# A change to a kernel

A Trainium2 kernel in Tile. Each change is traced through the code before it is run; then its result is given, and at the end why.

## The inputs

The reference program's inputs, by name, type and shape:

~~~text
x: float32 [8, 256, 256]
ctx_1024: float32 [8, 120, 256]
g_xattn: float32 [1]
g_ffn: float32 [1]
L0_xattn_w_q: float32 [256, 1024]
L0_xattn_w_kv: float32 [256, 2048]
L0_xattn_w_out: float32 [1024, 256]
L0_xattn_b_out: float32 [256]
L0_ffn_W1: float32 [8, 1024, 256]
L0_ffn_W2: float32 [8, 256, 1024]
L0_ffn_Wr: float32 [8, 256]
~~~

## The kernel

This version passes the check below.

~~~python
from contextlib import ExitStack
import concourse.bass as bass
import concourse.tile as tile
from concourse import mybir
from concourse.bass import ds, ts
from concourse.masks import make_identity
from concourse._compat import with_exitstack
F32 = mybir.dt.float32
AF = mybir.ActivationFunctionType
ALU = mybir.AluOpType
AX = mybir.AxisListType
P = 128
B, N, D = 8, 256, 256
M = 120
HEADS, DH = 16, 64
INNER = HEADS * DH
E, DFF = 8, 1024
T = B * N
NBLK = T // P
GB = 4
GT = GB * P
NG = NBLK // GB
DC = D // P
IC = INNER // P
FC = DFF // P
LN_EPS = 1e-5
QK_SCALE = DH**-0.5
@with_exitstack
def tile_gated_xattn_moe(
    ctx: ExitStack,
    tc: tile.TileContext,
    x: bass.AP,
    ctxT: bass.AP,
    g_xattn: bass.AP,
    g_ffn: bass.AP,
    w_q: bass.AP,
    w_kv: bass.AP,
    w_out: bass.AP,
    b_out: bass.AP,
    w1T: bass.AP,
    w2T: bass.AP,
    wrT: bass.AP,
    out: bass.AP,
):
    nc = tc.nc
    const = ctx.enter_context(tc.tile_pool(name="const", bufs=1))
    small = ctx.enter_context(tc.tile_pool(name="small", bufs=3))
    wexp = ctx.enter_context(tc.tile_pool(name="wexp", bufs=2))
    ps_big = ctx.enter_context(
        tc.tile_pool(name="ps_big", bufs=2, space=bass.MemoryType.PSUM)
    )
    ps_tr = ctx.enter_context(
        tc.tile_pool(name="ps_tr", bufs=2, space=bass.MemoryType.PSUM)
    )
    ps_mm = ctx.enter_context(
        tc.tile_pool(name="ps_mm", bufs=2, space=bass.MemoryType.PSUM)
    )
    ident = const.tile([P, P], F32, name="ident")
    make_identity(nc, ident)
    eps_t = const.tile([P, 1], F32, name="eps_t")
    nc.vector.memset(eps_t, LN_EPS)
    rank = const.tile([P, E], F32, name="rank")
    for e in range(E):
        nc.vector.memset(rank[:, e : e + 1], float(E - e))
    x_sb = const.tile([P, NBLK, D], F32, name="x_sb")
    x_v = x.rearrange("(n p) d -> p n d", p=P)
    xn2T = const.tile([P, DC, T], F32, name="xn2T")
    gate = const.tile([P, NBLK, E], F32, name="gate")
    wr_sb = const.tile([P, DC, E], F32, name="wr_sb")
    tg = const.tile([P, 2], F32, name="tg")
    bias_sb = const.tile([P, D], F32, name="bias_sb")
    def layer_norm_stats(blocks, tag):
        n = len(blocks)
        st = small.tile([P, n, nc.vector.BN_STATS_DIM], F32, tag="st", name=f"st_{tag}")
        mv = small.tile([P, n, nc.vector.BN_AGGR_DIM], F32, tag="mv", name=f"mv_{tag}", bufs=5)
        for i, blk in enumerate(blocks):
            nc.vector.bn_stats(st[:, i, :], x_sb[:, blk, :])
            nc.vector.bn_aggr(mv[:, i, :], st[:, i, :])
        sd = small.tile([P, n], F32, tag="sd", name=f"sd_{tag}")
        nc.scalar.activation(sd, mv[:, :, 1], AF.Sqrt, bias=eps_t)
        rstd = small.tile([P, n], F32, tag="rstd", name=f"rstd_{tag}", bufs=5)
        nc.vector.reciprocal(rstd, sd)
        return mv, rstd
    def layer_norm_T(dst, blocks, mv, rstd, pool, tag):
        trs = [
            ps_tr.tile([P, GB, P], F32, tag="tr", name=f"lnT_{tag}_{c}") for c in range(DC)
        ]
        for i, blk in enumerate(blocks):
            xn = pool.tile([P, D], F32, tag="xn", name=f"xn_{tag}_{i}")
            nc.vector.tensor_scalar(
                xn, x_sb[:, blk, :], mv[:, i, 0:1], rstd[:, i : i + 1],
                ALU.subtract, ALU.mult,
            )
            for c in range(DC):
                nc.tensor.transpose(trs[c][:, i, :], xn[:, ts(c, P)], ident)
        for c in range(DC):
            nc.vector.tensor_copy(dst[:, c, :], trs[c].rearrange("p n t -> p (n t)"))
    def router(g):
        pl = ps_mm.tile([P, 512], F32, tag="mm", name=f"pl_{g}")
        lg = pl[:, : GB * E].rearrange("p (n e) -> p n e", e=E)
        for i in range(GB):
            for c in range(DC):
                nc.tensor.matmul(
                    lg[:, i, :],
                    lhsT=xn2T[:, c, ts(g * GB + i, P)],
                    rhs=wr_sb[:, c, :],
                    start=(c == 0),
                    stop=(c == DC - 1),
                )
        def t3(tag):
            return small.tile([P, GB, E], F32, tag=tag, name=f"{tag}_{g}")
        def t2(tag):
            return small.tile([P, GB], F32, tag=tag, name=f"{tag}_{g}")
        def wide(t):
            return t.unsqueeze(2).to_broadcast([P, GB, E])
        rank3 = rank.unsqueeze(1).to_broadcast([P, GB, E])
        def pick(p, which):
            m = t2(f"m{which}")
            nc.vector.tensor_reduce(m, p, AX.X, ALU.max)
            sc = t3(f"sc{which}")
            nc.vector.tensor_tensor(sc, p, wide(m), ALU.is_equal)
            nc.vector.tensor_tensor(sc, sc, rank3, ALU.mult)
            s = t2(f"s{which}")
            nc.vector.tensor_reduce(s, sc, AX.X, ALU.max)
            oh = t3(f"oh{which}")
            nc.vector.tensor_tensor(oh, sc, wide(s), ALU.is_equal)
            return m, oh
        lmax = t2("lmax")
        nc.vector.tensor_reduce(lmax, lg, AX.X, ALU.max)
        p = t3("p")
        nc.vector.tensor_tensor(p, lg, wide(lmax), ALU.subtract)
        nc.scalar.activation(p, p, AF.Exp)
        m1, oh1 = pick(p, 1)
        p2 = t3("p2")
        nc.vector.tensor_scalar(p2, oh1, -2.0, None, ALU.mult)
        nc.vector.tensor_tensor(p2, p2, p, ALU.add)
        m2, oh2 = pick(p2, 2)
        den = t2("den")
        nc.vector.tensor_tensor(den, m1, m2, ALU.add)
        rden = t2("rden")
        nc.vector.reciprocal(rden, den)
        nc.vector.tensor_scalar(rden, rden, tg[:, 1:2], None, ALU.mult)
        nc.vector.tensor_tensor(oh1, oh1, oh2, ALU.add)
        nc.vector.tensor_tensor(oh1, oh1, p, ALU.mult)
        nc.vector.tensor_tensor(gate[:, ts(g, GB), :], oh1, wide(rden), ALU.mult)
    experts = {}
    def load_expert(e):
        w1 = wexp.tile([P, DC, DFF], F32, tag="w1", name=f"w1_{e}")
        nc.sync.dma_start(w1, w1T[e].rearrange("(c p) f -> p c f", p=P))
        w2 = wexp.tile([P, FC, D], F32, tag="w2", name=f"w2_{e}")
        nc.sync.dma_start(w2, w2T[e].rearrange("(c p) d -> p c d", p=P))
        experts[e] = (w1, w2)
    with tc.tile_pool(name="wattn", bufs=1) as wattn, tc.tile_pool(
        name="attn", bufs=2
    ) as ap:
        wq_sb = wattn.tile([P, DC, INNER], F32, name="wq_sb")
        wkv_sb = wattn.tile([P, DC, 2 * INNER], F32, name="wkv_sb")
        wo_sb = wattn.tile([P, IC, D], F32, name="wo_sb")
        ctxT_sb = wattn.tile([P, DC, B * M], F32, name="ctxT_sb")
        ctx_v = ctxT.rearrange("(c p) t -> p c t", p=P)
        wkv_v = w_kv.rearrange("(c p) f -> p c f", p=P)
        for g in range(NG):
            nc.sync.dma_start(x_sb[:, ts(g, GB), :], x_v[:, ts(g, GB), :])
        nc.scalar.dma_start(ctxT_sb, ctx_v)
        nc.scalar.dma_start(wkv_sb[:, :, :INNER], wkv_v[:, :, :INNER])
        nc.sync.dma_start(wq_sb, w_q.rearrange("(c p) f -> p c f", p=P))
        nc.scalar.dma_start(wkv_sb[:, :, INNER:], wkv_v[:, :, INNER:])
        for i, src in enumerate((g_xattn, g_ffn)):
            nc.gpsimd.dma_start(tg[:, i : i + 1], src.partition_broadcast(P))
        nc.gpsimd.dma_start(bias_sb, b_out.partition_broadcast(P))
        nc.sync.dma_start(wo_sb, w_out.rearrange("(c p) d -> p c d", p=P))
        nc.gpsimd.dma_start(wr_sb, wrT.rearrange("(c p) e -> p c e", p=P))
        load_expert(0)
        load_expert(1)
        ln1 = [
            layer_norm_stats(range(g * GB, (g + 1) * GB), f"a{g}") for g in range(NG)
        ]
        nc.scalar.activation(tg, tg, AF.Tanh)
        nc.vector.tensor_scalar(bias_sb, bias_sb, tg[:, 0:1], None, ALU.mult)
        MG = 2 * M
        def project(g):
            kT = ap.tile([P, IC, MG], F32, tag="kT", name=f"kT_{g}")
            for ci in range(0, IC, 2):
                pk = ps_mm.tile([P, 512], F32, tag="mm", name=f"pk_{g}_{ci}")
                for h in range(2):
                    for c in range(DC):
                        nc.tensor.matmul(
                            pk[:, ts(h, MG)],
                            lhsT=wkv_sb[:, c, ts(ci + h, P)],
                            rhs=ctxT_sb[:, c, ts(g, MG)],
                            start=(c == 0),
                            stop=(c == DC - 1),
                        )
                nc.vector.tensor_copy(
                    kT[:, ci : ci + 2, :].rearrange("p c m -> p (c m)"), pk[:, : 2 * MG]
                )
            vs = []
            for b in (2 * g, 2 * g + 1):
                v = ap.tile([M, INNER], F32, tag="v", name=f"v_{b}", bufs=3)
                for j in range(2):
                    pv = ps_mm.tile([P, 512], F32, tag="mm", name=f"pv_{b}_{j}")
                    for c in range(DC):
                        nc.tensor.matmul(
                            pv[:M, :],
                            lhsT=ctxT_sb[:, c, ts(b, M)],
                            rhs=wkv_sb[:, c, ds(INNER + j * 512, 512)],
                            start=(c == 0),
                            stop=(c == DC - 1),
                        )
                    nc.scalar.copy(v[:, ts(j, 512)], pv[:M, :])
                vs.append(v)
            xnT = ap.tile([P, DC, GT], F32, tag="xnT", name=f"xnT_{g}", bufs=1)
            layer_norm_T(xnT, range(g * GB, (g + 1) * GB), *ln1[g], ap, f"a{g}")
            nc.gpsimd.tensor_tensor(
                x_sb[:, ts(g, GB), :],
                x_sb[:, ts(g, GB), :],
                bias_sb.unsqueeze(1).to_broadcast([P, GB, D]),
                ALU.add,
            )
            qT = ap.tile([P, IC, GT], F32, tag="qT", name=f"qT_{g}", bufs=1)
            for ci in range(IC):
                pq = ps_mm.tile([P, 512], F32, tag="mm", name=f"pq_{g}_{ci}")
                for c in range(DC):
                    nc.tensor.matmul(
                        pq,
                        lhsT=wq_sb[:, c, ts(ci, P)],
                        rhs=xnT[:, c, :],
                        start=(c == 0),
                        stop=(c == DC - 1),
                    )
                nc.scalar.copy(qT[:, ci, :], pq)
            return qT, kT, vs
        def scores(u, qT, kT):
            b, o, nb = u
            bg = b % 2
            psc = ps_big.tile([P, 2, 512], F32, tag="big", name=f"psc_{b}_{o}_{nb}")
            for i in range(4):
                for j in range(2):
                    nc.tensor.matmul(
                        psc[:, j, ts(i, M)],
                        lhsT=qT[ts(j, DH), 4 * o + i, ds(bg * N + nb * P, P)],
                        rhs=kT[ts(j, DH), 4 * o + i, ts(bg, M)],
                        start=True,
                        stop=True,
                    )
            s4 = psc[:, :, : 4 * M].rearrange("p j (i m) -> p j i m", m=M)
            mx = small.tile([P, 8], F32, tag="mx", name=f"mx_{b}_{o}_{nb}")
            nc.vector.tensor_reduce(
                mx.rearrange("p (j i) -> p j i", i=4), s4, AX.X, ALU.max
            )
            pr = ap.tile([P, 8, M], F32, tag="pr", name=f"pr_{b}_{o}_{nb}", bufs=3)
            nc.vector.tensor_tensor(
                pr.rearrange("p (j i) m -> p j i m", i=4),
                s4,
                mx.rearrange("p (j i) -> p j i", i=4)
                .unsqueeze(3)
                .to_broadcast([P, 2, 4, M]),
                ALU.subtract,
            )
            nc.scalar.activation(pr, pr, AF.Exp, scale=QK_SCALE)
            sm = small.tile([P, 8], F32, tag="sm", name=f"sm_{b}_{o}_{nb}")
            nc.vector.tensor_reduce(sm, pr, AX.X, ALU.add)
            nc.vector.reciprocal(sm, sm)
            nc.gpsimd.tensor_tensor(
                pr, pr, sm.unsqueeze(2).to_broadcast([P, 8, M]), ALU.mult
            )
            return pr
        live = {}
        def finish(u, pr, v):
            b, o, nb = u
            if nb == 0:
                live["pT"] = ap.tile([M, 8, N], F32, tag="pT", name=f"pT_{b}_{o}")
            pT = live["pT"]
            for j in range(2):
                tr = ps_tr.tile([P, GB, P], F32, tag="tr", name=f"tr_{b}_{o}_{nb}_{j}")
                for i in range(4):
                    nc.tensor.transpose(tr[:M, i, :], pr[:, 4 * j + i, :], ident)
                nc.scalar.copy(pT[:, ts(j, 4), ts(nb, P)], tr[:M, :, :])
            if nb == 0:
                return
            if o == 0:
                live["oT"] = ap.tile([P, IC, N], F32, tag="oT", name=f"oT_{b}")
            oT = live["oT"]
            for h in range(2):
                po = ps_mm.tile([P, 2, N], F32, tag="mm", name=f"po_{b}_{o}_{h}")
                for k in range(2):
                    i = 2 * h + k
                    for j in range(2):
                        nc.tensor.matmul(
                            po[ts(j, DH), k, :],
                            lhsT=v[:, ts(2 * (4 * o + i) + j, DH)],
                            rhs=pT[:, 4 * j + i, :],
                            start=True,
                            stop=True,
                        )
                nc.vector.tensor_copy(oT[:, ds(4 * o + 2 * h, 2), :], po)
            if o == 0:
                return
            pw = ps_mm.tile([P, 2, D], F32, tag="mm", name=f"pw_{b}")
            for k in range(2):
                for ci in range(IC):
                    nc.tensor.matmul(
                        pw[:, k, :],
                        lhsT=oT[:, ci, ts(k, P)],
                        rhs=wo_sb[:, ci, :],
                        start=(ci == 0),
                        stop=(ci == IC - 1),
                    )
            nc.vector.scalar_tensor_tensor(
                x_sb[:, ts(b, 2), :], pw, tg[:, 0:1], x_sb[:, ts(b, 2), :],
                ALU.mult, ALU.add,
            )
            if b % 2 == 1:
                g = b // 2
                blocks = range(g * GB, (g + 1) * GB)
                st = layer_norm_stats(blocks, f"f{g}")
                layer_norm_T(xn2T[:, :, ts(g, GT)], blocks, *st, ap, f"f{g}")
                router(g)
        pending = None
        for g in range(NG):
            qT, kT, vs = project(g)
            for b in (2 * g, 2 * g + 1):
                for o in range(2):
                    for nb in range(2):
                        u = (b, o, nb)
                        pr = scores(u, qT, kT)
                        if pending is not None:
                            finish(*pending)
                        pending = (u, pr, vs[b % 2])
        finish(*pending)
    out_v = out.rearrange("(n p) d -> p n d", p=P)
    with tc.tile_pool(name="ffn", bufs=2) as fp:
        def up(e, g):
            w1 = experts[e][0]
            hT = fp.tile([P, FC, GT], F32, tag="hT", name=f"hT_{e}_{g}")
            for f in range(0, FC, 2):
                ph = ps_big.tile([P, 2, 512], F32, tag="big", name=f"ph_{e}_{g}_{f}")
                for k in range(2):
                    for c in range(DC):
                        nc.tensor.matmul(
                            ph[:, k, :],
                            lhsT=w1[:, c, ts(f + k, P)],
                            rhs=xn2T[:, c, ts(g, GT)],
                            start=(c == 0),
                            stop=(c == DC - 1),
                        )
                nc.scalar.activation(hT[:, f : f + 2, :], ph, AF.Silu)
            return hT
        def down(e, g, hT):
            w2 = experts[e][1]
            for half in range(2):
                pool, tag = ((ps_mm, "mm"), (ps_tr, "tr"))[half]
                py = pool.tile([P, 2, D], F32, tag=tag, name=f"py_{e}_{g}_{half}")
                for k in range(2):
                    i = 2 * half + k
                    for f in range(FC):
                        nc.tensor.matmul(
                            py[:, k, :],
                            lhsT=hT[:, f, ts(i, P)],
                            rhs=w2[:, f, :],
                            start=(f == 0),
                            stop=(f == FC - 1),
                        )
                for k in range(2):
                    blk = g * GB + 2 * half + k
                    nc.vector.scalar_tensor_tensor(
                        x_sb[:, blk, :], py[:, k, :], gate[:, blk, e : e + 1],
                        x_sb[:, blk, :], ALU.mult, ALU.add,
                    )
            if e == E - 1:
                nc.sync.dma_start(out_v[:, ts(g, GB), :], x_sb[:, ts(g, GB), :])
        pending = None
        for e in range(E):
            for g in range(NG):
                hT = up(e, g)
                if pending is not None:
                    down(*pending)
                    if g == 0 and e + 1 < E:
                        load_expert(e + 1)
                pending = (e, g, hT)
        down(*pending)
def kernel(**inputs):
    import numpy as _np
    import concourse.bacc as _bacc
    import concourse.tile as _tile
    from concourse import mybir as _mybir
    from concourse.bass_utils import run_bass_kernel_spmd as _run
    a = {name: _np.asarray(v) for name, v in inputs.items()}
    laid_out = {
        "x": a["x"].reshape(T, D),
        "ctxT": a["ctx_1024"].reshape(B * M, D).transpose(1, 0),
        "g_xattn": a["g_xattn"],
        "g_ffn": a["g_ffn"],
        "w_q": a["L0_xattn_w_q"],
        "w_kv": a["L0_xattn_w_kv"],
        "w_out": a["L0_xattn_w_out"],
        "b_out": a["L0_xattn_b_out"],
        "w1T": a["L0_ffn_W1"].transpose(0, 2, 1),
        "w2T": a["L0_ffn_W2"].transpose(0, 2, 1),
        "wrT": a["L0_ffn_Wr"].transpose(1, 0),
    }
    nc = _bacc.Bacc("TRN2", target_bir_lowering=False, num_devices=1)
    arrays, args = {}, []
    for name, v in laid_out.items():
        v = _np.ascontiguousarray(v)
        arrays[f"in_{name}_dram"] = v
        args.append(
            nc.dram_tensor(
                f"in_{name}_dram", v.shape, _mybir.dt.from_np(v.dtype), kind="ExternalInput"
            ).ap()
        )
    args.append(
        nc.dram_tensor(
            "out_0_dram", (T, D), _mybir.dt.from_np(_np.dtype("float32")), kind="ExternalOutput"
        ).ap()
    )
    with _tile.TileContext(nc) as tc:
        tile_gated_xattn_moe(tc, *args)
    r = _run(nc, [arrays], core_ids=[0])
    return r.results[0]["out_0_dram"].reshape(B, N, D)
~~~

## The check

Each version is built for the chip and then run in the instruction-level simulator with its race detector on. The run must end, and the outputs must be finite and agree with the reference within bounds. A version can fail by a data race, a semaphore race, a deadlock, NaN or inf, wrong values, a read of memory that it has not written, or a refusal by the build. The simulator fills memory that was never written with NaN and refuses most reads of bytes that still belong to an earlier tile. Tile gives a tile its slot at its first write; tiles of one tag take their slots in the order in which the code first writes them, while other ready work may be reordered; a deadlock over slots is found when the kernel is built.

## Change 1, to the kernel above

~~~diff
--- before.py
+++ after.py
@@ -6,6 +6,7 @@
 from concourse.masks import make_identity
 from concourse._compat import with_exitstack
 F32 = mybir.dt.float32
+I32 = mybir.dt.int32
 AF = mybir.ActivationFunctionType
 ALU = mybir.AluOpType
 AX = mybir.AxisListType
@@ -23,6 +24,12 @@
 DC = D // P
 IC = INNER // P
 FC = DFF // P
+XW = 272
+XID = D + E
+LASTS = E
+FULLS = 2 * NBLK - 1
+SURE = FULLS - (E - 1)
+NOWHERE = E * T
 LN_EPS = 1e-5
 QK_SCALE = DH**-0.5
 @with_exitstack
@@ -45,7 +52,6 @@
     nc = tc.nc
     const = ctx.enter_context(tc.tile_pool(name="const", bufs=1))
     small = ctx.enter_context(tc.tile_pool(name="small", bufs=3))
-    wexp = ctx.enter_context(tc.tile_pool(name="wexp", bufs=2))
     ps_big = ctx.enter_context(
         tc.tile_pool(name="ps_big", bufs=2, space=bass.MemoryType.PSUM)
     )
@@ -55,6 +61,8 @@
     ps_mm = ctx.enter_context(
         tc.tile_pool(name="ps_mm", bufs=2, space=bass.MemoryType.PSUM)
     )
+    routed = tc.dram_tile([E * T + P, XW], F32, name="routed")
+    acc = tc.dram_tile([T + P, D], F32, name="acc")
     ident = const.tile([P, P], F32, name="ident")
     make_identity(nc, ident)
     eps_t = const.tile([P, 1], F32, name="eps_t")
@@ -62,10 +70,24 @@
     rank = const.tile([P, E], F32, name="rank")
     for e in range(E):
         nc.vector.memset(rank[:, e : e + 1], float(E - e))
-    x_sb = const.tile([P, NBLK, D], F32, name="x_sb")
     x_v = x.rearrange("(n p) d -> p n d", p=P)
-    xn2T = const.tile([P, DC, T], F32, name="xn2T")
-    gate = const.tile([P, NBLK, E], F32, name="gate")
+    before = const.tile([P, P], F32, name="before")
+    nc.gpsimd.memset(before, 1.0)
+    nc.gpsimd.affine_select(
+        before, before, [[1, P]], ALU.is_gt, 0.0, base=0, channel_multiplier=-1
+    )
+    ones = const.tile([P, P], F32, name="ones")
+    nc.gpsimd.memset(ones, 1.0)
+    tally = const.tile([P, NBLK + 1, E], F32, name="tally")
+    nc.vector.memset(tally[:, 0, :], 0.0)
+    first_row = const.tile([P, E], F32, name="first_row")
+    for e in range(E):
+        nc.vector.memset(first_row[:, e : e + 1], float(e * T))
+    number = const.tile([P, NBLK], I32, name="number")
+    nc.gpsimd.iota(number, [[P, NBLK]], base=0, channel_multiplier=1)
+    empty = const.tile([P, XW], F32, name="empty")
+    nc.vector.memset(empty, 0.0)
+    nc.gpsimd.iota(empty[:, XID : XID + 1].bitcast(I32), [[0, 1]], base=T, channel_multiplier=1)
     wr_sb = const.tile([P, DC, E], F32, name="wr_sb")
     tg = const.tile([P, 2], F32, name="tg")
     bias_sb = const.tile([P, D], F32, name="bias_sb")
@@ -81,12 +103,15 @@
         rstd = small.tile([P, n], F32, tag="rstd", name=f"rstd_{tag}", bufs=5)
         nc.vector.reciprocal(rstd, sd)
         return mv, rstd
-    def layer_norm_T(dst, blocks, mv, rstd, pool, tag):
+    def layer_norm_T(dst, blocks, mv, rstd, pool, tag, rows=None):
         trs = [
             ps_tr.tile([P, GB, P], F32, tag="tr", name=f"lnT_{tag}_{c}") for c in range(DC)
         ]
         for i, blk in enumerate(blocks):
-            xn = pool.tile([P, D], F32, tag="xn", name=f"xn_{tag}_{i}")
+            if rows is None:
+                xn = pool.tile([P, D], F32, tag="xn", name=f"xn_{tag}_{i}")
+            else:
+                xn = rows[:, i, :D]
             nc.vector.tensor_scalar(
                 xn, x_sb[:, blk, :], mv[:, i, 0:1], rstd[:, i : i + 1],
                 ALU.subtract, ALU.mult,
@@ -95,14 +120,15 @@
                 nc.tensor.transpose(trs[c][:, i, :], xn[:, ts(c, P)], ident)
         for c in range(DC):
             nc.vector.tensor_copy(dst[:, c, :], trs[c].rearrange("p n t -> p (n t)"))
-    def router(g):
+    sends = []
+    def router(g, xn2T, rows):
         pl = ps_mm.tile([P, 512], F32, tag="mm", name=f"pl_{g}")
         lg = pl[:, : GB * E].rearrange("p (n e) -> p n e", e=E)
         for i in range(GB):
             for c in range(DC):
                 nc.tensor.matmul(
                     lg[:, i, :],
-                    lhsT=xn2T[:, c, ts(g * GB + i, P)],
+                    lhsT=xn2T[:, c, ts(i, P)],
                     rhs=wr_sb[:, c, :],
                     start=(c == 0),
                     stop=(c == DC - 1),
@@ -135,24 +161,66 @@
         nc.vector.tensor_scalar(p2, oh1, -2.0, None, ALU.mult)
         nc.vector.tensor_tensor(p2, p2, p, ALU.add)
         m2, oh2 = pick(p2, 2)
+        both = t3("both")
+        nc.vector.tensor_tensor(both, oh1, oh2, ALU.add)
+        for i in range(GB):
+            n = g * GB + i
+            nc.vector.tensor_tensor(
+                tally[:, n + 1, :], tally[:, n, :], both[:, i, :], ALU.add
+            )
+        pp = ps_mm.tile([P, 512], F32, tag="mm", name=f"pp_{g}")
+        nc.tensor.matmul(
+            pp[:, : GB * E],
+            lhsT=before,
+            rhs=both.rearrange("p n e -> p (n e)"),
+            start=True,
+            stop=False,
+        )
+        nc.tensor.matmul(
+            pp[:, : GB * E],
+            lhsT=ones,
+            rhs=tally[:, ts(g, GB), :].rearrange("p n e -> p (n e)"),
+            start=False,
+            stop=True,
+        )
         den = t2("den")
         nc.vector.tensor_tensor(den, m1, m2, ALU.add)
         rden = t2("rden")
         nc.vector.reciprocal(rden, den)
         nc.vector.tensor_scalar(rden, rden, tg[:, 1:2], None, ALU.mult)
-        nc.vector.tensor_tensor(oh1, oh1, oh2, ALU.add)
-        nc.vector.tensor_tensor(oh1, oh1, p, ALU.mult)
-        nc.vector.tensor_tensor(gate[:, ts(g, GB), :], oh1, wide(rden), ALU.mult)
-    experts = {}
-    def load_expert(e):
-        w1 = wexp.tile([P, DC, DFF], F32, tag="w1", name=f"w1_{e}")
-        nc.sync.dma_start(w1, w1T[e].rearrange("(c p) f -> p c f", p=P))
-        w2 = wexp.tile([P, FC, D], F32, tag="w2", name=f"w2_{e}")
-        nc.sync.dma_start(w2, w2T[e].rearrange("(c p) d -> p c d", p=P))
-        experts[e] = (w1, w2)
+        nc.vector.tensor_tensor(both, both, p, ALU.mult)
+        nc.vector.tensor_tensor(rows[:, :, D : D + E], both, wide(rden), ALU.mult)
+        nc.vector.tensor_copy(
+            rows[:, :, XID : XID + 1].bitcast(I32), number[:, ts(g, GB)].unsqueeze(2)
+        )
+        place = t3("place")
+        nc.vector.tensor_tensor(
+            place,
+            pp[:, : GB * E].rearrange("p (n e) -> p n e", e=E),
+            first_row.unsqueeze(1).to_broadcast([P, GB, E]),
+            ALU.add,
+        )
+        for which, oh in enumerate((oh1, oh2)):
+            nc.vector.tensor_tensor(oh, oh, place, ALU.mult)
+            slot = small.tile([P, GB], I32, tag=f"slot{which}", name=f"slot{which}_{g}")
+            with nc.allow_low_precision("row numbers under 2**24, exact"):
+                nc.vector.tensor_reduce(slot, oh, AX.X, ALU.add)
+            for i in range(GB):
+                send = nc.gpsimd.indirect_dma_start(
+                    out=routed[:, :],
+                    out_offset=bass.IndirectOffsetOnAxis(ap=slot[:, i : i + 1], axis=0),
+                    in_=rows[:, i, :],
+                    in_offset=None,
+                )
+                for other in sends:
+                    tc.declare_no_dep(
+                        send.ins, other.ins, reason="each row of a list is sent once"
+                    )
+                sends.append(send)
     with tc.tile_pool(name="wattn", bufs=1) as wattn, tc.tile_pool(
         name="attn", bufs=2
     ) as ap:
+        x_sb = wattn.tile([P, NBLK, D], F32, name="x_sb")
         wq_sb = wattn.tile([P, DC, INNER], F32, name="wq_sb")
         wkv_sb = wattn.tile([P, DC, 2 * INNER], F32, name="wkv_sb")
         wo_sb = wattn.tile([P, IC, D], F32, name="wo_sb")
@@ -170,8 +238,13 @@
         nc.gpsimd.dma_start(bias_sb, b_out.partition_broadcast(P))
         nc.sync.dma_start(wo_sb, w_out.rearrange("(c p) d -> p c d", p=P))
         nc.gpsimd.dma_start(wr_sb, wrT.rearrange("(c p) e -> p c e", p=P))
-        load_expert(0)
-        load_expert(1)
+        for e in range(E):
+            nc.scalar.dma_start(
+                routed[ts(e, T), :].rearrange("(n p) w -> p n w", p=P),
+                empty.unsqueeze(1).to_broadcast([P, NBLK, XW]),
+            )
+        nc.scalar.dma_start(routed[ds(NOWHERE, P), :], empty)
+        nc.scalar.dma_start(acc[ds(T, P), :], empty[:, :D])
         ln1 = [
             layer_norm_stats(range(g * GB, (g + 1) * GB), f"a{g}") for g in range(NG)
         ]
@@ -314,8 +387,15 @@
                 g = b // 2
                 blocks = range(g * GB, (g + 1) * GB)
                 st = layer_norm_stats(blocks, f"f{g}")
-                layer_norm_T(xn2T[:, :, ts(g, GT)], blocks, *st, ap, f"f{g}")
-                router(g)
+                nc.sync.dma_start(
+                    acc[ts(g, GT), :].rearrange("(n p) d -> p n d", p=P),
+                    x_sb[:, ts(g, GB), :],
+                )
+                xn2T = ap.tile([P, DC, GT], F32, tag="xn2T", name=f"xn2T_{g}", bufs=1)
+                rows = wattn.tile([P, GB, XW], F32, tag="rows", name=f"rows_{g}", bufs=2)
+                nc.gpsimd.memset(rows[:, :, XID + 1 :], 0.0)
+                layer_norm_T(xn2T, blocks, *st, ap, f"f{g}", rows)
+                router(g, xn2T, rows)
         pending = None
         for g in range(NG):
             qT, kT, vs = project(g)
@@ -328,57 +408,176 @@
                             finish(*pending)
                         pending = (u, pr, vs[b % 2])
         finish(*pending)
-    out_v = out.rearrange("(n p) d -> p n d", p=P)
-    with tc.tile_pool(name="ffn", bufs=2) as fp:
-        def up(e, g):
-            w1 = experts[e][0]
-            hT = fp.tile([P, FC, GT], F32, tag="hT", name=f"hT_{e}_{g}")
-            for f in range(0, FC, 2):
-                ph = ps_big.tile([P, 2, 512], F32, tag="big", name=f"ph_{e}_{g}_{f}")
-                for k in range(2):
-                    for c in range(DC):
-                        nc.tensor.matmul(
-                            ph[:, k, :],
-                            lhsT=w1[:, c, ts(f + k, P)],
-                            rhs=xn2T[:, c, ts(g, GT)],
-                            start=(c == 0),
-                            stop=(c == DC - 1),
-                        )
-                nc.scalar.activation(hT[:, f : f + 2, :], ph, AF.Silu)
+    with tc.tile_pool(name="wexp", bufs=1) as wexp, tc.tile_pool(
+        name="ffn", bufs=2
+    ) as fp:
+        w1_sb = wexp.tile([P, E, DC, DFF], F32, name="w1_sb")
+        w2_sb = wexp.tile([P, E, FC, D], F32, name="w2_sb")
+        for e in range(E):
+            nc.sync.dma_start(w1_sb[:, e], w1T[e].rearrange("(c p) f -> p c f", p=P))
+            nc.sync.dma_start(w2_sb[:, e], w2T[e].rearrange("(c p) d -> p c d", p=P))
+        def row(tag, n, dtype=F32):
+            return small.tile([P, n], dtype, tag=tag, name=tag, bufs=1)
+        pc = ps_mm.tile([P, 512], F32, tag="mm", name="pc")
+        nc.tensor.matmul(
+            pc[:, :E], lhsT=ones, rhs=tally[:, NBLK, :], start=True, stop=True
+        )
+        tiles_i = row("tiles_i", E, I32)
+        nc.vector.tensor_scalar(tiles_i, pc[:, :E], float(P - 1), None, ALU.add)
+        nc.vector.tensor_scalar(tiles_i, tiles_i, 7, None, ALU.arith_shift_right)
+        full = row("full", E)
+        nc.vector.tensor_scalar(full, tiles_i, -1.0, 0.0, ALU.add, ALU.max)
+        last_row = row("last_row", E, I32)
+        nc.vector.scalar_tensor_tensor(
+            last_row, full, float(P), first_row, ALU.mult, ALU.add
+        )
+        upto = row("upto", E)
+        one8 = row("one8", E)
+        nc.vector.memset(one8, 1.0)
+        nc.vector.tensor_tensor_scan(upto, one8, full, 0.0, ALU.mult, ALU.add)
+        at = row("at", FULLS)
+        nc.gpsimd.iota(
+            at, [[1, FULLS]], base=-FULLS, channel_multiplier=0,
+            allow_small_or_imprecise_dtypes=True,
+        )
+        nc.vector.tensor_scalar(at, at, upto[:, E - 1 : E], None, ALU.add)
+        past = small.tile([P, FULLS, E], F32, tag="past", name="past", bufs=1)
+        skipped = small.tile([P, FULLS, E], F32, tag="skipped", name="skipped", bufs=1)
+        shape = [P, FULLS, E]
+        nc.vector.tensor_tensor(
+            past,
+            upto.unsqueeze(1).to_broadcast(shape),
+            at.unsqueeze(2).to_broadcast(shape),
+            ALU.is_le,
+        )
+        nc.vector.tensor_tensor(
+            skipped, past, full.unsqueeze(1).to_broadcast(shape), ALU.mult
+        )
+        expert = row("expert", FULLS)
+        nc.vector.tensor_reduce(expert, past, AX.X, ALU.add)
+        expert_i = row("expert_i", FULLS, I32)
+        nc.vector.tensor_copy(expert_i, expert)
+        before_it = row("before_it", FULLS)
+        nc.vector.tensor_reduce(before_it, skipped, AX.X, ALU.add)
+        nc.vector.tensor_tensor(before_it, at, before_it, ALU.subtract)
+        nc.vector.tensor_scalar(before_it, before_it, float(P), None, ALU.mult)
+        nc.vector.scalar_tensor_tensor(
+            expert, expert, float(T), before_it, ALU.mult, ALU.add
+        )
+        used = row("used", FULLS)
+        nc.vector.tensor_scalar(used, at, 0.0, None, ALU.is_ge)
+        nc.vector.tensor_scalar(expert, expert, float(-NOWHERE), None, ALU.add)
+        nc.vector.tensor_tensor(expert, expert, used, ALU.mult)
+        full_row = row("full_row", FULLS, I32)
+        nc.vector.tensor_scalar(full_row, expert, float(NOWHERE), None, ALU.add)
+        def load(i):
+            xt = fp.tile([P, XW], F32, tag="xt", name=f"xt_{i}", bufs=6)
+            if i < LASTS:
+                start = nc.sync.value_load(
+                    last_row[0:1, i : i + 1], min_val=0, max_val=NOWHERE - P
+                )
+            else:
+                j = i - LASTS
+                start = nc.sync.value_load(
+                    full_row[0:1, j : j + 1], min_val=0, max_val=NOWHERE
+                )
+            nc.sync.dma_start(xt, routed[ds(start, P), :])
+            return xt
+        def weights(i, xt):
+            if i < LASTS:
+                return w1_sb[:, i], w2_sb[:, i], xt[:, D + i : D + i + 1]
+            j = i - LASTS
+            e = nc.vector.value_load(expert_i[0:1, j : j + 1], min_val=0, max_val=E - 1)
+            w1 = fp.tile([P, DC, DFF], F32, tag="w1", name=f"w1_{i}")
+            nc.vector.tensor_copy(
+                w1.rearrange("p c f -> p (c f)"),
+                w1_sb[:, ds(e, 1)].rearrange("p e c f -> p (e c f)"),
+            )
+            w2 = fp.tile([P, FC, D], F32, tag="w2", name=f"w2_{i}")
+            nc.vector.tensor_copy(
+                w2.rearrange("p c d -> p (c d)"),
+                w2_sb[:, ds(e, 1)].rearrange("p e c d -> p (e c d)"),
+            )
+            gate = fp.tile([P, 1], F32, tag="gate", name=f"gate_{i}", bufs=4)
+            nc.vector.tensor_copy(gate, xt[:, D : D + E][:, ds(e, 1)])
+            return w1, w2, gate
+        def turn(i, xt):
+            tr = ps_tr.tile([P, DC, P], F32, tag="tr", name=f"xtT_{i}")
+            for c in range(DC):
+                nc.tensor.transpose(tr[:, c, :], xt[:, ts(c, P)], ident)
+            xT = fp.tile([P, DC, P], F32, tag="xT", name=f"xT_{i}", bufs=3)
+            nc.vector.tensor_copy(xT, tr)
+            return xT
+        def up(i, xT, w1):
+            ph = ps_big.tile([P, FC, P], F32, tag="big", name=f"ph_{i}")
+            for f in range(FC):
+                for c in range(DC):
+                    nc.tensor.matmul(
+                        ph[:, f, :],
+                        lhsT=w1[:, c, ts(f, P)],
+                        rhs=xT[:, c, :],
+                        start=(c == 0),
+                        stop=(c == DC - 1),
+                    )
+            hT = fp.tile([P, FC, P], F32, tag="hT", name=f"hT_{i}")
+            nc.scalar.activation(hT, ph, AF.Silu)
             return hT
-        def down(e, g, hT):
-            w2 = experts[e][1]
-            for half in range(2):
-                pool, tag = ((ps_mm, "mm"), (ps_tr, "tr"))[half]
-                py = pool.tile([P, 2, D], F32, tag=tag, name=f"py_{e}_{g}_{half}")
-                for k in range(2):
-                    i = 2 * half + k
-                    for f in range(FC):
-                        nc.tensor.matmul(
-                            py[:, k, :],
-                            lhsT=hT[:, f, ts(i, P)],
-                            rhs=w2[:, f, :],
-                            start=(f == 0),
-                            stop=(f == FC - 1),
-                        )
-                for k in range(2):
-                    blk = g * GB + 2 * half + k
-                    nc.vector.scalar_tensor_tensor(
-                        x_sb[:, blk, :], py[:, k, :], gate[:, blk, e : e + 1],
-                        x_sb[:, blk, :], ALU.mult, ALU.add,
-                    )
-            if e == E - 1:
-                nc.sync.dma_start(out_v[:, ts(g, GB), :], x_sb[:, ts(g, GB), :])
-        pending = None
-        for e in range(E):
-            for g in range(NG):
-                hT = up(e, g)
+        last_add = []
+        def down(i, hT, w2, gate, xt):
+            py = ps_mm.tile([P, 512], F32, tag="mm", name=f"py_{i}")
+            for f in range(FC):
+                nc.tensor.matmul(
+                    py[:, :D],
+                    lhsT=hT[:, f, :],
+                    rhs=w2[:, f, :],
+                    start=(f == 0),
+                    stop=(f == FC - 1),
+                )
+            y = fp.tile([P, D], F32, tag="y", name=f"y_{i}", bufs=3)
+            nc.vector.tensor_scalar(y, py[:, :D], gate, None, ALU.mult)
+            sure = i >= N_TILES - SURE
+            add = nc.gpsimd.indirect_dma_start(
+                out=out[:, :] if sure else acc[:, :],
+                out_offset=bass.IndirectOffsetOnAxis(
+                    ap=xt[:, XID : XID + 1].bitcast(I32), axis=0
+                ),
+                in_=y,
+                in_offset=None,
+                compute_op=ALU.add,
+            )
+            if last_add:
+                tc.add_manual_dep(
+                    add.ins,
+                    last_add[-1].ins.name,
+                    mybir.DependencyInfo(
+                        mybir.DependencyClass.Sync, mybir.DependencyReason.DATA
+                    ),
+                    reason="sums of one token",
+                )
+            last_add.append(add)
+            if i == N_TILES - SURE - 1:
+                move = nc.sync.dma_start(out, acc[:T, :])
+                last_add.append(move)
+        N_TILES = LASTS + FULLS
+        AHEAD = 4
+        xts = {i: load(i) for i in range(AHEAD)}
+        ready, pending = {}, None
+        with tc.manual_schedule(engines={mybir.EngineType.PE}):
+            for i in range(N_TILES):
+                if i == 0:
+                    ready[0] = (turn(0, xts[0]), weights(0, xts[0]))
+                if i + AHEAD < N_TILES:
+                    xts[i + AHEAD] = load(i + AHEAD)
+                xT, (w1, w2, gate) = ready.pop(i)
+                if i + 1 < N_TILES:
+                    nxt = xts[i + 1]
+                    w = weights(i + 1, nxt)
+                    ready[i + 1] = (turn(i + 1, nxt), w)
+                hT = up(i, xT, w1)
                 if pending is not None:
                     down(*pending)
-                    if g == 0 and e + 1 < E:
-                        load_expert(e + 1)
-                pending = (e, g, hT)
-        down(*pending)
+                pending = (i, hT, w2, gate, xts.pop(i))
+            down(*pending)
 def kernel(**inputs):
     import numpy as _np
     import concourse.bacc as _bacc
~~~

### Trace

1. Hunks in order.
- Constants: `XW` 272, `XID` 264, `LASTS` 8, `FULLS` 31, `SURE` 24, `NOWHERE` 16384.
- `wexp` leaves the top scope; DRAM tiles `routed` [16512, 272] and `acc` [2176, 256] arrive.
- `const` loses `x_sb`, `xn2T`, `gate`; gains `before`, `ones`, `tally`, `first_row`, `number`, `empty`.
- `layer_norm_T` can write `rows[:, i, :D]`.
- `router`: `both`, `tally`, PSUM `pp` (tag mm), `place`, `slot0/1`, scatters into `routed`.
- `x_sb` moves to `wattn`; fills of `routed` and `acc[T:]`.
- `finish`: store to `acc`, tiles `xn2T`, `rows`.
- Expert phase: `w1_sb`, `w2_sb`, schedule rows, 39 tiles, scatter-adds into `acc` or `out`, `move`.

2. SBUF, attention phase, bytes per partition. `wattn`: 16384 (`x_sb`) + 8192 + 16384 + 8192 + 7680 + 2×4352 (`rows`) = 65536. `ap`: kT 15360, v 12288, xnT 4096, xn 2048, qT 16384, pr 11520, pT 16384, oT 16384, xn2T 4096 = 98560. `const` is about 4.5 KiB. `small` is about 7.6 KiB, with `past` and `skipped` at 992 each. The total is about 172 KiB against about 208 KiB usable.

3. SBUF, expert phase. `w1_sb` is 8×2×1024×4 = 65536 and `w2_sb` is the same. `fp`: xt 6×1088 = 6528, w1 16384, w2 16384, gate under 256, xT 3072, hT 8192, y 3072, about 53.9 KB. That gives 131072 + 53900 = 180.6 KiB, and about 193 KiB with `const` and `small`, some 15 KiB under the limit. PSUM tags keep their sizes: `ph` is 4096 bytes as `big` was, `tr` in `turn` 1024 under a tag of 2048, `pp`, `pc`, `py` 2048.

4. Positions. The mask test is f − p > 0, so `before[p, f]` = 1 for p < f. The first `pp` matmul counts earlier tokens of the block per expert. The second (`start=False`, same 32 columns) adds the partition sum of `tally[:, n]`, the earlier blocks. For g=0 it reads `tally[:, 0:4]`: row 0 from the memset, rows 1–3 written just above. For g=3 it reads rows 12–15, and row 16 feeds `pc`. Slots are e×2048 + count with count ≤ 2047, all unique, which supports `declare_no_dep`. That call names only pairs of sends, so the fill-to-send and send-to-load order on `routed` likely stays. `rows` is fully written: 0:256, 256:264, 264, and the memset of 265:272.

5. Tile counts. Does `tiles_i` round wrongly? Count + 127 is an integer, exact in fp32, and the shift by 7 gives the ceiling. Counts sum to 4096. Take 512 each: tiles 4, `full` 3, `upto` 3…24. `at` = j − 31 + 24 = j − 7, used from j=7, so 24 tiles. The sum of `full` is at least 4096/128 − 8 = 24 and at most 31, since each full ≤ (count−1)/128. So j ≥ 7, i ≥ 15 = `N_TILES - SURE`, is always a used tile of 128 real tokens, with ids below 2048: inside `out`.

6. Expert index. For `at` = 0: `past` all 0, expert 0, row 0. For `at` = 3: `upto[0]` ≤ 3, expert 1, `before_it` = 3 − 3 = 0, row 2048. For `at` = 23: expert 7, 23 − 21 = 2, row 14336 + 256. Since `at` < `upto[7]`, expert ≤ 7. For negative `at`, expert is 0 and `full_row` is 16384, rows of `empty`. `expert_i` is copied before `expert` is overwritten. `last_row` ≤ 14336 + 15×128 = 16256 = `NOWHERE - P`, which meets the bound.

7. Padding rows. `empty` has x = 0, gates 0, id T + p. Silu(0) = 0, so y = 0, added to `acc[T + p]`, which was zero-filled. Every tile starts at a multiple of 128 and the fill pattern `(n p) w` puts id T + p at row p, so ids are unique within one scatter. The Trainium skill (DMA: Bandwidth & Descriptors) requires that, and requires that an accumulating DMA wait for the earlier DMA on the same bytes.

8. The add chain. i = 0…14 add into `acc`, each with a Sync edge to `last_add[-1]`. After i=14, `move` reads `acc[:T]`, a tracked DRAM tile, behind add 14. `move` is appended, so add 15 waits on it, and adds 16…38 chain on. `acc[:T]` was written by four stores of `x_sb`, each after both batches' `scalar_tensor_tensor` of that group. Every token receives two adds. A token's last-tile adds land in `acc` and are carried by `move`.

9. Slots under the fixed PE order. Written order per trip: turn(i+1), up(i), down(i−1).
- `xt` (6): `load(i+4)` needs xt_{i−2}, whose last reader is add(i−2), written in trip i−1.
- `w1` (2): the w1_{i+1} copy needs up(i−1), trip i−1.
- `w2` (2): the w2_{i+1} copy needs w2_{i−1}, released by down(i−1), which is written later in trip i.

Is the last a cycle? down(i−1) follows turn(i+1) and up(i) on PE. turn(i+1) needs xt_{i+1} and a `tr` slot, freed by the xT_{i−1} copy. up(i) needs xT_i and w1_i from the trip before. None needs w2_{i+1}. First case i=9: w2_10 takes the slot of w2_8. Only PE is pinned, so the vector copy can be placed after down(8). The same-tag order w2_8, w2_9, w2_10 holds. `gate` (4), `xT` (3), `hT` (2) and `y` (3) each free at least one trip earlier. No cycle forms in the printed lines.

10. Legality. GpSimd touches only SBUF and DRAM, and the accumulate DMAs are on its queue as that DMA page asks. Each vector instruction has at most one PSUM input. The int32 reduce into `slot` sits inside `allow_low_precision`. `tensor_tensor_scan` writes fp32. The shift has int32 in and out. The register-offset copies read SBUF through a later dim within the partition: offset e×2048 elements, e ≤ 7. Each fill is 2048 descriptors of 1088 bytes, far under 65,535 per engine. The matmuls into `ph` open and close each f group in turn, so a `start` clears only bits of finished groups. The `value_load` count is 31 on sync for full tiles plus 8, and 31 on vector; the Trainium skill does not say how many registers exist.

11. Weighing. No fault is certain. Space has margin, indices stay in range for any routing, padding is finite, and the sums match the dense form because unselected experts had gate 0. The riskiest new access is the scatter-add into `out` after the copy from `acc`, closed by `last_add.append(move)` with the Sync edge. Remaining possibilities, in the order met: a build refusal over registers or an integer operand, a slot deadlock on `w2`, a race report on the indirect DMAs. The forecast is a pass.

Verdict before the run: it passes the check (chance of passing: 66 in 100).

### Result

The version passed the check.

## Why change 1 passed

A near version read memory that it had not written, or went out of bounds:

~~~text
RuntimeError: Attempt to read data for sbuf tensor rows_0_766 (id: 95) accessed memory that's partially uninitialized
~~~

From that version to this one:

~~~diff
--- before.py
+++ after.py
@@ -394,4 +394,5 @@
                 xn2T = ap.tile([P, DC, GT], F32, tag="xn2T", name=f"xn2T_{g}", bufs=1)
                 rows = wattn.tile([P, GB, XW], F32, tag="rows", name=f"rows_{g}", bufs=2)
+                nc.gpsimd.memset(rows[:, :, XID + 1 :], 0.0)
                 layer_norm_T(xn2T, blocks, *st, ap, f"f{g}", rows)
                 router(g, xn2T, rows)
~~~

The check refuses most reads of memory that the kernel has not written. The rule comes from the check and the message, not from a skill page. The tightest place is the send `in_=rows[:, i, :]`, which reads all `XW` = 272 columns of a block.

`layer_norm_T` writes columns 0 to 255, the gate product writes 256 to 263 (`D : D + E`), and the copy of `number` writes 264 (`XID`). Seven columns per block, 265 to 271, are left. Only `nc.gpsimd.memset(rows[:, :, XID + 1 :], 0.0)` writes them, once for each new `rows` tile.

The near version lacks that line and stops on `rows_0_766`, "partially uninitialized": group 0's tile, with 265 of 272 columns written. The message names no instruction; the reader is likely the first send, since the transposes read only `:D`. No compute reads those columns of `xt`, so on a chip the omission would likely change no output (not run). The earlier kernel had no `rows`, and its `xn` was written whole.

The other tight place is the scatter-add into `out`. The experts' full tiles number at least 4096/128 − 8 = 24 = `SURE`, so tiles 15 to 38 carry ids below 2048, and `last_add.append(move)` puts add 15 behind the copy.

The trace in hindsight. Step 4 decided it: it counted the columns of `rows` and credited "the memset of 265:272". Step 11 named another access as riskiest.

Step 10 is false in "Each fill is 2048 descriptors of 1088 bytes". That holds for eight fills; the `NOWHERE` fill moves 128 rows of 1088 bytes and the `acc` fill 128 rows of 1024 bytes. Its "offset e×2048 elements" holds for the `w1` and `w2` copies only; the `gate` copy, `xt[:, D : D + E][:, ds(e, 1)]`, has an offset of e elements. Step 8 is false in "each with a Sync edge" for add 0, since `last_add` is still empty there; the edges begin with add 1.

Steps 4, 8 and 9 rested on builder behaviour that is not printed: the `affine_select` test, the reach of `declare_no_dep`, the tracking of `acc` before `move`, and what `manual_schedule` pins.

The result settles the doubts over registers, integer operands, the `w2` slots and race reports, for the build and the simulator only.

To carry over. When a change pads a tile's row (here to `XW` = 272) and a DMA sends the whole row, list the column ranges written for each new tile and check that they cover the full width before the first send.
